# A change to a kernel

A Trainium2 kernel in raw Bass. Each change is traced through the code before it is run; then its result is given, and at the end why.

## The inputs

The reference program's inputs, by name, type and shape:

~~~text
x: float32 [4, 512, 256]
ctx_1024: float32 [4, 512, 256]
g_xattn: float32 [2]
g_ffn: float32 [2]
L0_xattn_wq: float32 [256, 256]
L0_xattn_bq: float32 [256]
L0_xattn_wk: float32 [256, 256]
L0_xattn_bk: float32 [256]
L0_xattn_wv: float32 [256, 256]
L0_xattn_bv: float32 [256]
L0_xattn_wo: float32 [256, 256]
L0_xattn_bo: float32 [256]
L0_xattn_pos_bias: float32 [512, 512]
L0_xattn_gamma: float32 [256]
L0_xattn_beta: float32 [256]
L0_xattn_w1: float32 [256, 1024]
L0_xattn_b1: float32 [1024]
L0_xattn_w2: float32 [1024, 256]
L0_xattn_b2: float32 [256]
L0_ffn_w_router: float32 [8, 256]
L0_ffn_w1_stack: float32 [8, 256, 256]
L0_ffn_w2_stack: float32 [8, 256, 256]
L0_ffn_ws1: float32 [512, 256]
L0_ffn_ws2: float32 [256, 512]
L1_xattn_Wq: float32 [256, 256]
L1_xattn_Wk: float32 [256, 256]
L1_xattn_Wv: float32 [256, 256]
L1_xattn_gru_wih: float32 [768, 256]
L1_xattn_gru_whh: float32 [768, 256]
L1_xattn_gru_bih: float32 [768]
L1_xattn_gru_bhh: float32 [768]
L1_xattn_slot_norm_w: float32 [256]
L1_xattn_input_norm_w: float32 [256]
L1_ffn_router_w: float32 [8, 256]
L1_ffn_gate_w: float32 [8, 256, 512]
L1_ffn_gate_b: float32 [8, 512]
L1_ffn_up_w: float32 [8, 256, 512]
L1_ffn_up_b: float32 [8, 512]
L1_ffn_down_w: float32 [8, 512, 256]
L1_ffn_down_b: float32 [8, 256]
~~~

## The kernel

This version passes the check below. Parts that the changes do not touch are left out, as marked.

~~~python
from contextlib import ExitStack
import numpy as np
import concourse.bass as bass
from concourse import mybir
from concourse.alu_op_type import AluOpType as ALU
P = 128
F32 = mybir.dt.float32
F32R = mybir.dt.float32r
BF16 = mybir.dt.bfloat16
I32 = mybir.dt.int32
U32 = mybir.dt.uint32
ACT = mybir.ActivationFunctionType
AX = mybir.AxisListType.X
B, T, D = 4, 512, 256
# ... lines 15 to 17 left out
HC = H // P
BAND = 64
E = 8
FS = 512
SC = FS // P
F1 = 256
F2 = 512
G = 256
CAP = B * T + G
NG = B * T * 2 // G + E
XROWS = E * CAP + 2 * G
ITERS = 3
# ... lines 30 to 39 stand in the diff
COLS = {}
for _name, _n in (("bq", C), ("bk", C), ("bv", C), ("gamma", C), ("beta", C), ("b1", HC), ("w_in", C), ("w_slot", C),
                  ("bih", 3 * C), ("bhh", 3 * C), ("gate_b", E * F2 // P), ("up_b", E * F2 // P)):
    _at = sum(n for _, n in COLS.values())
    COLS[_name] = (_at, _n)
NCOLS = sum(n for _, n in COLS.values())
ROWS = {"bo": 0, "gamma": D, "beta": 2 * D, "b2": 3 * D, "g": 4 * D}
NROWS = 4 * D + 4
def build(nc, x, ctx_in, cols, rows, wq, wk, wv, wo, pos_bias, w1, w2, router1, m1_w1, m1_w2, ws1, ws2,
          Wq, Wk, Wv, wih, whh, router2, gate_w, up_w, down_w, down_b, out):
    top = ExitStack()
    with top:
        def sb(name, shape, dt=F32, where=None):
            return (where or top).enter_context(nc.sbuf_tensor(name, shape, dt))
        sems = {}
        def sem(name):
            if name not in sems:
                sems[name] = top.enter_context(nc.semaphore(name))
            return sems[name]
        x_base = nc.dram_tensor("x_base", (2, B, T, D), F32, kind="Internal").ap()
        routed = [nc.dram_tensor(f"routed{m}", (XROWS, D), F32, kind="Internal").ap() for m in range(2)]
        outputs = nc.dram_tensor("outputs", (NG * G, D), F32, kind="Internal").ap()
        PS = top.enter_context(nc.psum_tensor("PS", [P, 8, 512], F32))
# ... lines 63 to 65 left out
        ones_bf = sb("ones_bf", [P, P], BF16)
        zeros = sb("zeros", [P, G // P, D])
# ... lines 68 to 76 left out
        ebase = sb("ebase", [P, E])
        iota_g = sb("iota_g", [P, 32])
        rw = [sb(f"rw{m}", [P, C, E], F32R) for m in range(4)]
        dest = [sb(f"dest{m}", [P, B, TT, 2], I32) for m in range(2)]
        share = [sb(f"share{m}", [P, B, TT, 2]) for m in range(2)]
        carry = sb("carry", [P, TT + 1, E])
        expert_of = sb("expert_of", [P, B, TT, 2])
        source = sb("source", [P, B, TT, 2], I32)
        table = [sb(f"table{m}", [1, 64], I32) for m in range(2)]
        tfi = sb("tfi", [P, 2, E], I32)
        two = range(2)
        X = [sb(f"X{h}", [P, TT, D]) for h in two]
        EMB = [sb(f"EMB{h}", [P, TT, D]) for h in two]
        S0 = [sb(f"S0{h}", [P, C, T]) for h in two]
        S1 = [sb(f"S1{h}", [P, TT, D]) for h in two]
        S2 = [sb(f"S2{h}", [P, TT, D]) for h in two]
        HB = [sb(f"HB{h}", [P, HC, T]) for h in two]
        RT = [sb(f"RT{h}", [P, 2, C, T], F32R) for h in two]
        st6 = [sb(f"st6{h}", [P, TT, 6]) for h in two]
        mv = [sb(f"mv{h}", [P, TT, 2]) for h in two]
        ve = [sb(f"ve{h}", [P, TT]) for h in two]
        rstd = [sb(f"rstd{h}", [P, TT]) for h in two]
        kb = [sb(f"kb{h}", [P, 2, C]) for h in two]
        RTM = [sb(f"RTM{h}", [P, 8, TT, E]) for h in two]
        rix = [sb(f"rix{h}", [P, TT, E], U32) for h in two]
        rbf = [sb(f"rbf{h}", [P, 2, TT, E], BF16) for h in two]
# ... lines 103 to 117 left out
        def bank(h, k):
            return PS[:, 4 * h + k, :]
        def banks(h, k, n=2):
            return PS[:, 4 * h + k:4 * h + k + n, :]
# ... lines 122 to 141 left out
        moe = [Moe(), Moe()]
        def moe_buffers(m, f):
            w = moe[m]
# ... lines 145 to 148 left out
            w.raw = sb(f"raw{m}", [P, w.cols], F32, st)
            w.split = [sb(f"split{m}{i}", [P, 2, w.cols], F32R, st) for i in two]
            w.xg = sb(f"xg{m}", [P, G // P, D], F32, st)
            w.xt = sb(f"xt{m}", [P, 2, C, G], F32R, st)
            w.act = sb(f"act{m}", [P, 2, w.ups, G], F32, st)
            w.h = sb(f"h{m}", [P, w.fc, G], F32, st)
            w.hs = sb(f"hs{m}", [P, 2, w.fc, G], F32R, st)
            w.y = sb(f"y{m}", [P, G // P, D], F32, st)
# ... lines 157 to 164 left out
        KK = [sb(f"KK{h}", [P, 2, C, T], F32R, part_c) for h in two]
        HT = [sb(f"HT{h}", [P, C, T], F32, part_c) for h in two]
        HTS = [sb(f"HTS{h}", [P, 2, C, T], F32R, part_c) for h in two]
        VP = [sb(f"VP{h}", [P, TT, D + 4], F32, part_c) for h in two]
        SM = [sb(f"SM{h}", [P, 5, TT], F32, part_c) for h in two]
        gbias = sb("gbias", [P, 3 * C], F32, part_c)
        raw_wih = HB[0][:, 0:3, :].rearrange("p a b -> p (a b)").rearrange("p (c o) -> p c o", c=C)
        raw_wv = HB[0][:, 3, :].rearrange("p (c o) -> p c o", c=C)
        raw_whh = HB[1][:, 0:3, :].rearrange("p a b -> p (a b)").rearrange("p (c o) -> p c o", c=C)
        raw_q = HB[1][:, 3, :].rearrange("p (c o) -> p c o", c=C)
        raw_k = HB[1][:, 4, :].rearrange("p (c o) -> p c o", c=C)
        rows_h = [HB[h][:, 4:8, :].rearrange("p a b -> p (a b)").rearrange("p (k j d) -> p k j d", k=2, d=D) for h in two]
        def gate_slot(h, d, k):
            if d == 0:
                return HB[h][:, 4 + k]
            return (S1[h][:, 0:2].rearrange("p j d -> p (j d)"), S1[h][:, 2:4].rearrange("p j d -> p (j d)"), S0[h][:, 0], S0[h][:, 1])[k]
        part_c.close()
        moe_buffers(1, F2)
        DB = sb("DB", [P, E, D], F32, part_m[1])
        hbg = sb("hbg", [P, E * F2 // P], F32, part_m[1])
        part_m[1].close()
        pairs = [(pair, 2 * pair + h, h) for pair in range(PAIRS) for h in two]
        of_pair = [[(n, h) for p_, n, h in pairs if p_ == pair] for pair in range(PAIRS)]
        def stages_a(engine):
            for pair in range(PAIRS):
# ... lines 190 to 196 stand in the diff
            return n // 2 * 2 * (ITERS + 1) + 2 * it + n % 2 + 1
        def slot_lo_count(n, it):
            return n // 2 * 2 * ITERS + 2 * it + n % 2 + 1
        slot_hi_count = slot_lo_count
        def up_weights(m, w, u, c, f):
            at = (u * C + c) * w.fc * P + f * P
            return slice(at, at + P)
        def down_weights(m, w, f):
            at = w.ups * C * w.fc * P + f * D
            return slice(at, at + D)
        def expert_sources(m, e):
            srcs = (m1_w1, m1_w2) if m == 0 else (gate_w, up_w, down_w)
            at = 0
            for src in srcs:
                ap = src[e].rearrange("(c p) o -> p c o", p=P)
                n = ap.shape[1] * ap.shape[2]
                yield ap, at, n
                at += n
        def bounds(eng, m, e):
            return (eng.value_load(table[m][0:1, e:e + 1], min_val=0, max_val=NG - 1),
                    eng.value_load(table[m][0:1, E + e:E + e + 1], min_val=1, max_val=NG))
        def counted(eng, m):
            eng.wait_ge(sem(f"m{m}_table"), 1)
        def moe_end(eng, m, total):
            for name, value in (("xg", 16 * (total + 2)), ("turned", total + 1), ("xhi", total + 1), ("xlo", total + 1),
# ... lines 222 to 238 stand in the diff
                sp.dma_start(routed[m][bass.ds(r, G), :].rearrange("(a p) d -> p a d", p=P), zeros[:]).then_inc(sem(f"filled{m}"), 16)
            sp.wait_ge(sem(f"filled{m}"), 16 * (2 + E))
            sp.wait_ge(sem("outputs_filled"), 48)
            for h in two:
                sp.wait_ge(sem(f"scattered{h}"), 16 * 2 * TT * PAIRS * (m + 1))
            group_in(0)
# ... lines 245 to 252 stand in the diff
                    sp.wait_ge(sem(f"m{m}_turned"), t + 2)
                    group_in(t + 2)
                    counted(sp, m)
# ... lines 256 to 274 stand in the diff
                act.wait_ge(sem(f"m{m}_turned"), n)
                act.activation(w.xt[:, 0], PS[:, 4, :].rearrange("p (c g) -> p c g", c=C), ACT.Copy).then_inc(sem(f"m{m}_xhi"), 1)
            x_hi(1)
            for e in range(E):
                lo, hi = bounds(act, m, e)
                with act.Fori(lo, hi) as t:
                    for f in range(w.fc):
                        act.wait_ge(sem(f"m{m}_up"), t * w.fc + f + 1)
                        if m == 0:
                            act.activation(w.act[:, f % 2, 0], PS[:, f, 0:G], ACT.Relu).then_inc(sem(f"m{m}_act"), 1)
                        else:
                            b = e * w.fc + f
                            act.activation(w.act[:, f % 2, 0], PS[:, f, 0:G], ACT.Tanh, bias=hbg[:, b:b + 1], scale=0.5)
                            act.activation(w.act[:, f % 2, 1], PS[:, f, 0:G], ACT.Identity, bias=hbg[:, b:b + 1], scale=0.5).then_inc(sem(f"m{m}_act"), 1)
# ... lines 289 to 296 left out
        def moe_dve(dve, m):
            w = moe[m]
            def x_lo(n):
                dve.wait_ge(sem(f"m{m}_xhi"), n)
                dve.tensor_tensor(w.xt[:, 1], PS[:, 4, :].rearrange("p (c g) -> p c g", c=C), w.xt[:, 0].bitcast(F32),
                                  ALU.subtract).then_inc(sem(f"m{m}_xlo"), 1)
            x_lo(1)
            for e in range(E):
                lo, hi = bounds(dve, m, e)
                with dve.Fori(lo, hi) as t:
                    for f in range(w.fc):
                        dve.wait_ge(sem(f"m{m}_act"), t * w.fc + f + 1)
                        a = w.act[:, f % 2]
                        if m == 0:
                            dve.scalar_tensor_tensor(out=w.h[:, f], in0=PS[:, f, 0:G], scalar=0.0, in1=a[:, 0],
                                                     op0=ALU.max, op1=ALU.mult).then_inc(sem(f"m{m}_h"), 1)
                        else:
# ... lines 314 to 316 left out
                            dve.scalar_tensor_tensor(out=w.h[:, f], in0=PS[:, f, G:2 * G], scalar=col("up_b", e * w.fc + f),
                                                     in1=a[:, 0], op0=ALU.add, op1=ALU.mult).then_inc(sem(f"m{m}_h"), 1)
                        if f:
                            dve.wait_ge(sem(f"m{m}_hhi"), t * w.fc + f)
                            dve.tensor_tensor(w.hs[:, 1, f - 1], w.h[:, f - 1], w.hs[:, 0, f - 1].bitcast(F32), ALU.subtract).then_inc(sem(f"m{m}_hlo"), 1)
                    dve.wait_ge(sem(f"m{m}_hhi"), t * w.fc + w.fc)
                    dve.tensor_tensor(w.hs[:, 1, w.fc - 1], w.h[:, w.fc - 1], w.hs[:, 0, w.fc - 1].bitcast(F32), ALU.subtract).then_inc(sem(f"m{m}_hlo"), 1)
                    x_lo(t + 2)
                    dve.wait_ge(sem(f"m{m}_down"), t + 1)
                    dve.wait_ge(sem(f"m{m}_yout"), 16 * t + 1)
                    if m == 0:
                        dve.tensor_copy(w.y[:], PS[:, 5:7, 0:D]).then_inc(sem(f"m{m}_y"), 1)
                    else:
                        dve.tensor_tensor(w.y[:], PS[:, 5:7, 0:D], DB[:, e].unsqueeze(1).to_broadcast([P, G // P, D]),
                                          ALU.add).then_inc(sem(f"m{m}_y"), 1)
            moe_end(dve, m, hi)
        def moe_pe(pe, m):
            w = moe[m]
            def turn_rows(n):
                pe.wait_ge(sem(f"m{m}_xg"), 16 * n)
                for c in range(C):
                    for a in range(G // P):
                        ins = pe.transpose(PS[:, 4, c * G + a * P:c * G + (a + 1) * P], w.xg[:, a, c * P:(c + 1) * P], ident[:])
                ins.then_inc(sem(f"m{m}_turned"), 1)
            turn_rows(1)
            for e in range(E):
                s = w.split[e % 2]
                pe.wait_ge(sem(f"m{m}_lo"), e + 1)
                lo, hi = bounds(pe, m, e)
                with pe.Fori(lo, hi) as t:
                    pe.wait_ge(sem(f"m{m}_xlo"), t + 1)
                    for f in range(w.fc):
                        for u in range(w.ups):
                            for c in range(C):
                                at = up_weights(m, w, u, c, f)
                                ins = product(pe, PS[:, f, u * G:(u + 1) * G], (s[:, 0, at], s[:, 1, at]),
# ... lines 353 to 355 left out
                    pe.wait_ge(sem(f"m{m}_y"), t + 1)
                    for f in range(w.fc):
                        pe.wait_ge(sem(f"m{m}_hlo"), t * w.fc + f + 1)
                        at = down_weights(m, w, f)
                        for a in range(G // P):
                            tok = slice(a * P, (a + 1) * P)
                            ins = product(pe, PS[:, 5 + a, 0:D], (w.hs[:, 0, f, tok], w.hs[:, 1, f, tok]), (s[:, 0, at], s[:, 1, at]),
                                          f == 0, f == w.fc - 1)
                    ins.then_inc(sem(f"m{m}_down"), 1)
            if m == 0:
                moe_end(pe, m, hi)
# ... lines 367 to 383 stand in the diff
            chained()
            step(dve.tensor_copy(tf[:, 2, 0:1], tf[:, 1, 0:1]))
            for e in range(1, E):
                chained()
                step(dve.tensor_tensor(tf[:, 2, e:e + 1], tf[:, 2, e - 1:e], tf[:, 1, e:e + 1], ALU.add))
            chained()
            step(dve.tensor_tensor(tf[:, 3, 0:E], tf[:, 2, 0:E], tf[:, 1, 0:E], ALU.subtract))
            shape = [P, 32, E]
            past = tf[:, 4].rearrange("p (t e) -> p t e", e=E)
            step(dve.tensor_tensor(past, iota_g[:].unsqueeze(2).to_broadcast(shape), tf[:, 2, 0:E].unsqueeze(1).to_broadcast(shape), ALU.is_ge))
            chained()
            step(dve.tensor_reduce(tf[:, 5, 0:32], past, AX, ALU.add))
            step(dve.tensor_tensor(tf[:, 6].rearrange("p (t e) -> p t e", e=E), past, tf[:, 1, 0:E].unsqueeze(1).to_broadcast(shape), ALU.mult))
            chained()
            step(dve.tensor_reduce(tf[:, 5, 32:64], tf[:, 6].rearrange("p (t e) -> p t e", e=E), AX, ALU.add))
            chained()
            step(dve.tensor_tensor(tf[:, 5, 64:96], iota_g[:], tf[:, 5, 32:64], ALU.subtract))
            step(dve.tensor_scalar(tf[:, 5, 0:32], tf[:, 5, 0:32], float(CAP), None, ALU.mult))
            chained()
            step(dve.scalar_tensor_tensor(out=tf[:, 5, 96:128], in0=tf[:, 5, 64:96], scalar=float(G), in1=tf[:, 5, 0:32], op0=ALU.mult, op1=ALU.add))
            chained()
            step(dve.tensor_copy(table[m][:, 2 * E + 32:3 * E + 32], tf[0:1, 7, 0:E]))
            step(dve.tensor_copy(table[m][:, 0:E], tf[0:1, 3, 0:E]))
            step(dve.tensor_copy(table[m][:, E:2 * E], tf[0:1, 2, 0:E]))
            dve.tensor_copy(table[m][:, 2 * E:2 * E + 32], tf[0:1, 5, 96:128]).then_inc(sem(f"m{m}_table"), 1)
            step(dve.scalar_tensor_tensor(out=tf[:, 0, 0:E], in0=tf[:, 3, 0:E], scalar=float(G), in1=ebase[:], op0=ALU.mult, op1=ALU.subtract))
            which = tf[:, 4].rearrange("p (q e) -> p q e", e=E)
            shape = [P, B * TT * 2, E]
            step(dve.tensor_tensor(which, iota_e[:].unsqueeze(1).to_broadcast(shape),
                                   expert_of[:].rearrange("p n j k -> p (n j k)").unsqueeze(2).to_broadcast(shape), ALU.is_equal))
            chained()
            step(dve.tensor_tensor(which, which, tf[:, 0, 0:E].unsqueeze(1).to_broadcast(shape), ALU.mult))
            chained()
            step(dve.tensor_reduce(tf[:, 1, 0:B * TT * 2], which, AX, ALU.add))
            chained()
            dve.tensor_tensor(source[:].rearrange("p n j k -> p (n j k)"), tf[:, 1, 0:B * TT * 2],
                              dest[m][:].rearrange("p n j k -> p (n j k)"), ALU.add).then_inc(sem("source"), 1)
        block = top.enter_context(nc.Block())
        @block.sync
        def _(sp):
# ... lines 424 to 430 left out
            def load_residual(n, h):
                if n >= 2:
                    sp.wait_ge(sem(f"x_out{h}"), 16 * (n // 2))
                sp.dma_start(X[h][:], x[n].rearrange("(j p) d -> p j d", p=P)).then_inc(sem(f"x_in{h}"), 16)
            load_next(0)
            for k, src in enumerate((wq, wk, wv)):
                sp.dma_start(HB[1][:, k].rearrange("p (c o) -> p c o", c=C), src.rearrange("(c p) o -> p c o", p=P)).then_inc(sem("w3_in"), 16)
# ... lines 438 to 443 left out
            sp.dma_start(WO[:], wo.rearrange("(c p) o -> p c o", p=P)).then_inc(sem("wplain_in"), 16)
            sp.dma_start(W2[:], w2.rearrange("(c p) o -> p c o", p=P)).then_inc(sem("wplain_in"), 16)
            sp.dma_start(WS2[:], ws2.rearrange("(c p) o -> p c o", p=P)).then_inc(sem("wplain_in"), 16)
            sp.wait_ge(sem("pool_c"), 1)
            for m in two:
                for k in range(2):
                    sp.dma_start(routed[m][E * CAP + k * G:E * CAP + (k + 1) * G].rearrange("(a p) d -> p a d", p=P), zeros[:])\
                      .then_inc(sem(f"filled{m}"), 16)
            for k in range(3):
                sp.dma_start(outputs.rearrange("(k p q a) d -> k p q (a d)", k=3, p=P, a=G // P)[k],
                             zeros[:].rearrange("p a d -> p (a d)").unsqueeze(1).to_broadcast([P, NG // 3, G // P * D]))\
# ... lines 455 to 460 stand in the diff
                elif stage == "down":
                    sp.wait_ge(sem("batch_a"), n + 1)
# ... lines 463 to 473 stand in the diff
                        sp.wait_ge(sem("batch_c"), n - 1)
                        sp.wait_ge(sem(f"x_out{h}"), 16 * (PAIRS + pair))
                        sp.wait_ge(sem("dest"), B + n - 1)
# ... lines 477 to 490 stand in the diff
                        sp.wait_ge(sem(f"x_out{h}"), 16 * (2 * PAIRS + pair))
                    sp.dma_start(X[h][:], x_base[1, n].rearrange("(j p) d -> p j d", p=P)).then_inc(sem(f"x_in{h}"), 16)
                for n, h in of_pair[pair]:
                    sp.wait_ge(sem("combined"), B + n + 1)
                    sp.dma_start(out[n].rearrange("(j p) d -> p j d", p=P), X[h][:]).then_inc(sem(f"x_out{h}"), 16)
            for h in two:
                sp.wait_ge(sem(f"x_out{h}"), 16 * 3 * PAIRS)
        @block.gpsimd
        def _(pool):
            pool.memset(zeros[:], 0.0).then_inc(sem("pool_c"), 1)
            pool.memset(ident[:], 0.0).then_inc(sem("pool_c"), 1)
            pool.memset(ones[:], 1.0).then_inc(sem("pool_c"), 1)
            pool.memset(minus_half[:], -0.5).then_inc(sem("pool_c"), 1)
            pool.memset(ones_bf[:], 1.0).then_inc(sem("pool_c"), 1)
            pool.memset(carry[:], 0.0).then_inc(sem("pool_c"), 1)
            pool.iota(iota_e[:], pattern=[[1, E]], base=0, channel_multiplier=0, allow_small_or_imprecise_dtypes=True).then_inc(sem("pool_c"), 1)
            pool.iota(ebase[:], pattern=[[CAP, E]], base=0, channel_multiplier=0, allow_small_or_imprecise_dtypes=True).then_inc(sem("pool_c"), 1)
# ... lines 508 to 511 left out
            pool.affine_select(out=tri[:], in_=ones_bf[:], compare_op=ALU.is_gt, fill=0.0, base=0,
# ... lines 513 to 519 left out
            def scatter(m, n, h):
                pool.wait_ge(sem("dest"), m * B + n + 1)
                for j in range(TT):
                    for kk in range(2):
                        pool.indirect_dma_start(out=routed[m], out_offset=bass.IndirectOffsetOnAxis(ap=dest[m][:, n, j, kk:kk + 1], axis=0),
                                                in_=S2[h][:, j], in_offset=None).then_inc(sem(f"scattered{h}"), 16)
            for h in two:
# ... lines 527 to 537 left out
            raw_r = [HB[1][:, 7, m * C * E:(m + 1) * C * E].rearrange("p (c o) -> p c o", c=C) for m in two]
            split = [(raw_r[0], rw[0][:], rw[1][:]), (raw_r[1], rw[2][:], rw[3][:]),
                     (raw_w1, W1[:, 0], W1[:, 1]), (raw_ws1, WS1[:, 0], WS1[:, 1])]
            for raw, hi, lo in split:
                pool.tensor_copy(hi, raw).then_inc(sem("pool_c"), 1)
            for k, (raw, hi, lo) in enumerate(split):
                pool.wait_ge(sem("pool_c"), 13 + k + 1)
                pool.tensor_tensor(lo, raw, hi.bitcast(F32), ALU.subtract).then_inc(sem("w1_split"), 1)
            for stage, n, h in stages_a("pool"):
                if stage == "in":
                    power(h)
                elif stage == "turn":
                    pool.wait_ge(sem("inT_ps"), n + 1)
                    pool.tensor_tensor(EMB[h][:], EMB[h][:], tiles(row("bo")), ALU.add).then_inc(sem("embo"), 1)
                elif stage == "attn":
                    power(h)
                elif stage == "aT":
                    pool.wait_ge(sem("r_norm"), n + 1)
                    if n == 0:
                        after(pool, "be1")
                    pool.tensor_tensor(S1[h][:], S2[h][:], tiles(row("gamma")), ALU.mult).then_inc(sem("atok"), 1)
                    pool.wait_ge(sem("atok"), 2 * n + 1)
                    pool.tensor_tensor(S1[h][:], S1[h][:], tiles(bb[:]), ALU.add).then_inc(sem("atok"), 1)
                    pool.wait_ge(sem(f"x_in{h}"), 16 * (n // 2 + 1))
                    pool.tensor_tensor(X[h][:], X[h][:], tiles(be1[:]), ALU.add).then_inc(sem("xbeta"), 1)
                elif stage == "ffn":
                    power(h)
# ... lines 565 to 571 stand in the diff
            moe_pool(pool, 0)
            def gather(m, n, h):
                for j in range(TT):
                    for kk in range(2):
                        pool.indirect_dma_start(out=rows_h[h][:, kk, j], out_offset=None, in_=outputs,
                                                in_offset=bass.IndirectOffsetOnAxis(ap=source[:, n, j, kk:kk + 1], axis=0))\
                            .then_inc(sem(f"rows{h}"), 16)
            def all_stored(m):
                pool.wait_ge(sem("source"), m + 1)
                total = pool.value_load(table[m][0:1, 2 * E - 1:2 * E], min_val=1, max_val=NG)
                moe_end(pool, m, total)
            pool.wait_ge(sem("cw_hi"), 48)
            pool.wait_ge(sem("cw_raw"), 80)
            pool.tensor_tensor(VW[:, 1], raw_wv, VW[:, 0].bitcast(F32), ALU.subtract).then_inc(sem("cw_lo"), 1)
            all_stored(0)
            for pair in range(PAIRS):
                for n, h in of_pair[pair]:
                    if n == 1:
                        after(pool, "gt_ps")
                    if pair:
                        pool.wait_ge(sem("batch_c"), n - 1)
                    gather(0, n, h)
                    power(h)
                    power(h)
                if pair == 0:
                    pool.tensor_tensor(WIH[:, 1], raw_wih, WIH[:, 0].bitcast(F32), ALU.subtract).then_inc(sem("cw_lo"), 1)
                    pool.tensor_tensor(WHH[:, 1], raw_whh, WHH[:, 0].bitcast(F32), ALU.subtract).then_inc(sem("cw_lo"), 1)
                for steps in slot_steps[pair * ITERS:(pair + 1) * ITERS]:
                    for q, it, n, h in steps:
                        power(h)
                    for q, it, n, h in steps:
                        for d in range(C):
                            pool.wait_ge(sem("n_gate"), C * q + d + 1)
# ... lines 605 to 613 stand in the diff
                for n, h in of_pair[pair]:
                    if pair:
                        pool.wait_ge(sem("combined"), B + n - 1)
                    gather(1, n, h)
        @block.scalar
        def _(act):
            for m in two:
                act.sem_inc(sem(f"m{m}_y"), 1)
                act.sem_inc(sem(f"m{m}_yout"), 1)
            act.wait_ge(sem("const_in"), 32)
            once(act.activation(tanh_g[:], rowv[:, ROWS["g"]:ROWS["g"] + 4], ACT.Tanh), "tanh_g")
            once(act.activation(hbq[:], col("bq", 0, C), ACT.Copy, scale=0.5), "hbq")
            act.wait_ge(sem("w3_in"), 48)
            raw = HB[1][:, 0:3, :]
            once(act.activation(W3[:, 0].rearrange("p w c o -> p w (c o)"), raw, ACT.Copy), "w3_hi")
            def turned_hi(m, n, h):
                act.wait_ge(sem("xnT_ps"), m * B + n + 1)
                act.activation(RT[h][:, 0], banks(h, 2), ACT.Copy).then_inc(sem("xnT_hi"), 1)
            def route_exp(m, n, h):
                act.wait_ge(sem("rt_sub"), m * B + n + 1)
                act.activation(RTM[h][:, 1], RTM[h][:, 0], ACT.Exp).then_inc(sem("rt_exp"), 1)
            for stage, n, h in stages_a("act"):
# ... lines 636 to 638 left out
                elif stage == "qk":
# ... lines 640 to 656 left out
                elif stage == "v":
                    act.wait_ge(sem("ek_ps"), n + 1)
                    act.activation(HB[h][:, 0:2], banks(h, 2), ACT.Copy).then_inc(sem("ek"), 1)
                elif stage == "aT":
# ... lines 661 to 665 left out
                elif stage == "hid":
# ... lines 667 to 669 left out
                elif stage == "xnT":
                    turned_hi(0, n, h)
                elif stage == "logits":
                    route_exp(0, n, h)
                elif stage == "up":
# ... lines 675 to 679 left out
            act.wait_ge(sem("m0_table"), 1)
            moe_act(act, 0)
            after(act, "gt_ps")
            once(act.activation(GT[:, 0], PS[:, 7, :].rearrange("p (c o) -> p c o", c=C), ACT.Copy), "gt_hi")
            for pair in range(PAIRS):
                for n, h in of_pair[pair]:
                    act.wait_ge(sem("inT_ps"), B + n + 1)
# ... lines 687 to 690 left out
                    act.wait_ge(sem("aT_ps"), B + n + 1)
                    act.activation(HT[h][:], banks(h, 2), ACT.Copy).then_inc(sem("slot_new"), 1)
                    act.activation(HTS[h][:, 0], banks(h, 2), ACT.Copy).then_inc(sem("slot_hi"), 1)
                for n, h in of_pair[pair]:
                    act.wait_ge(sem("kk_ps"), n + 1)
                    act.wait_ge(sem("inT_lo"), B + n + 1)
# ... lines 697 to 700 left out
                    act.wait_ge(sem("v_ps"), B + n + 1)
# ... lines 702 to 742 left out
            act.wait_ge(sem("m1_table"), 1)
# ... lines 744 to 747 left out
        def _(dve):
            k = [0]
            def step(ins):
                k[0] += 1
                ins.then_inc(sem("dve_step"), 1)
# ... lines 753 to 755 left out
            def normalise(h, src, dst, eps, final):
                for j in range(TT):
                    ins = dve.bn_stats(st6[h][:, j], src[:, j])
# ... lines 759 to 767 left out
                for j in range(TT):
                    ins = dve.tensor_scalar(dst[:, j], src[:, j], mv[h][:, j, 0:1], rstd[h][:, j:j + 1], ALU.subtract, ALU.mult)
                final(ins)
            def lo_part(h, ps, name):
                dve.tensor_tensor(RT[h][:, 1], ps, RT[h][:, 0].bitcast(F32), ALU.subtract).then_inc(sem(name), 1)
            def choose(m, n, h, eps, gate):
                R = RTM[h]
                lg = bank(h, 0)[:, 0:TT * E].rearrange("p (j e) -> p j e", e=E)
                q = m * B + n
# ... lines 777 to 779 left out
                dve.tensor_tensor(R[:, 0], lg, R[:, 7, :, 0:1].to_broadcast([P, TT, E]), ALU.subtract).then_inc(sem("rt_sub"), 1)
# ... lines 781 to 806 left out
                step(dve.tensor_copy(rbf[h][:, 0], R[:, 6]))
# ... lines 808 to 810 left out
                dve.tensor_copy(rbf[h][:, 1], carry[:, 0:TT]).then_inc(sem("chosen"), 1)
# ... lines 812 to 818 left out
            def place(m, n, h):
                R = RTM[h]
                q = m * B + n
                dve.wait_ge(sem("rank_ps"), q + 1)
                rank = bank(h, 1)[:, 0:TT * E].rearrange("p (j e) -> p j e", e=E)
                step(dve.tensor_tensor(R[:, 0], rank, ebase[:].unsqueeze(1).to_broadcast([P, TT, E]), ALU.add))
# ... lines 825 to 830 left out
                dve.tensor_copy(dest[m][:, n], R[:, 3, :, 0:2]).then_inc(sem("dest"), 1)
            def turned_lo(m, n, h):
                dve.wait_ge(sem("xnT_hi"), m * B + n + 1)
# ... lines 834 to 843 left out
            for h in two:
                embed(h, h)
            after(dve, "w3_hi")
            once(dve.tensor_tensor(W3[:, 1].rearrange("p w c o -> p w (c o)"), HB[1][:, 0:3, :],
                                   W3[:, 0].rearrange("p w c o -> p w (c o)").bitcast(F32), ALU.subtract), "w3_split")
# ... lines 849 to 852 left out
            for stage, n, h in stages_a("dve"):
                if stage == "in":
                    embed(n, h)
                elif stage == "turn":
                    dve.wait_ge(sem("inT_hi"), n + 1)
                    lo_part(h, banks(h, 0), "inT_lo")
                elif stage == "qk":
# ... lines 860 to 871 left out
                    dve.tensor_tensor(kb[h][:, 1], col("bk", 0, C), kb[h][:, 0], ALU.subtract).then_inc(sem("kbias"), 1)
                    dve.wait_ge(sem("th"), n + 1)
                    step(dve.tensor_scalar(HB[h][:, 6:8], HB[h][:, 6:8], 0.5, 0.5, ALU.mult, ALU.add))
                elif stage == "v":
# ... lines 876 to 878 left out
                elif stage == "den":
                    dve.wait_ge(sem("den_ps"), n + 1)
                    step(dve.reciprocal(S0[h][:], banks(h, 2)))
                elif stage == "num":
# ... lines 883 to 890 left out
                elif stage == "attn":
# ... lines 892 to 900 left out
                elif stage == "aT":
                    for c in range(C):
                        dve.wait_ge(sem("aT"), C * n + c + 1)
                        dve.tensor_tensor(RT[h][:, 1, c], S0[h][:, c], RT[h][:, 0, c].bitcast(F32), ALU.subtract).then_inc(sem("aT_lo"), 1)
                elif stage == "hid":
# ... lines 906 to 908 left out
                elif stage == "ffn":
# ... lines 910 to 913 left out
                    normalise(h, S2[h], S1[h], 1e-5, step)
                    chained()
                    dve.wait_ge(sem("xbeta"), n + 1)
                    step(dve.tensor_tensor(S1[h][:], S1[h][:], tiles(g1[:]), ALU.mult))
                    chained()
                    step(dve.tensor_tensor(X[h][:], X[h][:], S1[h][:], ALU.add))
                    chained()
                    normalise(h, X[h], S2[h], 1e-5, lambda ins: ins.then_inc(sem("xn"), 1))
                elif stage == "xnT":
                    turned_lo(0, n, h)
                elif stage == "logits":
# ... lines 925 to 937 stand in the diff
                dve.wait_ge(sem(f"x_in{h}"), 16 * PAIRS + (32 * (n // 2 + 1) if m == 0 else 32 * PAIRS + 16 * (n // 2 + 1)))
                dve.wait_ge(sem(f"rows{h}"), 16 * 2 * TT * (m * PAIRS + n // 2 + 1))
                for kk in range(2):
                    for j in range(TT):
                        ins = dve.scalar_tensor_tensor(out=X[h][:, j], in0=rows_h[h][:, kk, j], scalar=share[m][:, n, j, kk:kk + 1],
                                                       in1=X[h][:, j], op0=ALU.mult, op1=ALU.add)
                        if kk == 1 and j == TT - 1:
                            ins.then_inc(sem("combined"), 1)
                        elif j == TT - 1:
                            step(ins)
                            chained()
            after(dve, "gt_hi")
            once(dve.tensor_tensor(GT[:, 1], PS[:, 7, :].rearrange("p (c o) -> p c o", c=C), GT[:, 0].bitcast(F32), ALU.subtract), "gt_lo")
# ... lines 951 to 954 left out
            for pair in range(PAIRS):
# ... lines 956 to 978 left out
                for n, h in of_pair[pair]:
                    dve.wait_ge(sem("inT_hi"), B + n + 1)
                    dve.tensor_tensor(RT[h][:, 1], S0[h][:], RT[h][:, 0].bitcast(F32), ALU.subtract).then_inc(sem("inT_lo"), 1)
                    dve.wait_ge(sem("slot_hi"), slot_hi_count(n, 0))
                    dve.tensor_tensor(HTS[h][:, 1], banks(h, 2), HTS[h][:, 0].bitcast(F32), ALU.subtract).then_inc(sem("slot_lo"), 1)
                for n, h in of_pair[pair]:
                    dve.wait_ge(sem("kk_hi"), n + 1)
                    dve.tensor_tensor(KK[h][:, 1], S0[h][:], KK[h][:, 0].bitcast(F32), ALU.subtract).then_inc(sem("kk_lo"), 1)
                for steps in slot_steps[pair * ITERS:(pair + 1) * ITERS]:
# ... lines 988 to 998 left out
                    for q, it, n, h in steps:
                        dve.wait_ge(sem("sn_hi"), q + 1)
                        dve.tensor_tensor(RT[h][:, 1], S0[h][:], RT[h][:, 0].bitcast(F32), ALU.subtract).then_inc(sem("sn_lo"), 1)
# ... lines 1002 to 1043 left out
                    if steps[0][1] < ITERS - 1:
                        for q, it, n, h in steps:
                            dve.wait_ge(sem("slot_hi"), slot_hi_count(n, it + 1))
                            dve.tensor_tensor(HTS[h][:, 1], HT[h][:], HTS[h][:, 0].bitcast(F32), ALU.subtract).then_inc(sem("slot_lo"), 1)
                for n, h in of_pair[pair]:
# ... lines 1049 to 1052 left out
                    normalise(h, X[h], S2[h], 1e-5, lambda ins: ins.then_inc(sem("batch_c"), 1))
# ... lines 1054 to 1059 left out
            table_dve(dve, 1, step, chained)
            dve.wait_ge(sem("m1_table"), 1)
            dve.wait_ge(sem("db_in"), 16)
            moe_dve(dve, 1)
            for pair in range(PAIRS):
# ... lines 1065 to 1067 left out
        def _(pe):
            def turn(h, k, src, name):
                for c in range(C):
                    for j in range(TT):
                        ins = pe.transpose(bank(h, k + c)[:, j * P:(j + 1) * P], src[:, j, c * P:(c + 1) * P], ident[:])
                ins.then_inc(sem(name), 1)
            def parts(t, *at):
                return tuple(t[(slice(None), i) + at] for i in two)
# ... lines 1076 to 1078 left out
            def logits(m, n, h):
                pe.wait_ge(sem("xnT_lo"), m * B + n + 1)
# ... lines 1081 to 1085 left out
            def ranks(m, n, h):
                pe.wait_ge(sem("chosen"), m * B + n + 1)
                pe.matmul(bank(h, 1)[:, 0:TT * E], tri[:], rbf[h][:, 0].rearrange("p j e -> p (j e)"), start=True, stop=False)
                pe.matmul(bank(h, 1)[:, 0:TT * E], ones_bf[:], rbf[h][:, 1].rearrange("p j e -> p (j e)"), start=False, stop=True)\
                  .then_inc(sem("rank_ps"), 1)
            pe.wait_ge(sem("pool_c"), 11)
            for stage, n, h in stages_a("pe"):
                if stage == "turn":
                    pe.wait_ge(sem("emb"), n + 1)
                    if n >= 2:
                        pe.wait_ge(sem("dest"), n - 1)
                    turn(h, 0, EMB[h], "inT_ps")
                elif stage == "qk":
# ... lines 1099 to 1118 left out
                elif stage == "v":
# ... lines 1120 to 1130 left out
                elif stage in ("den", "num"):
# ... lines 1132 to 1134 left out
                    b, src = (2, 0) if stage == "den" else (0, 2)
                    w = HB[h][:, src:src + 2].rearrange("p b (a d) -> p (b a) d", d=D)
# ... lines 1137 to 1140 left out
                elif stage == "attn":
# ... lines 1142 to 1148 left out
                elif stage == "aT":
                    pe.wait_ge(sem("r_norm"), n + 1)
                    turn(h, 2, S2[h], "aT_ps")
                elif stage == "hid":
# ... lines 1153 to 1159 left out
                elif stage == "ffn":
# ... lines 1161 to 1165 left out
                    ins.then_inc(sem("ffn_ps"), 1)
                elif stage == "xnT":
                    turn_xn(0, n, h, "xn")
                elif stage == "logits":
                    logits(0, n, h)
                elif stage == "up":
                    for f in range(SC):
                        if f >= 2:
                            pe.wait_ge(sem("sh_relu"), SC * n + f - 1)
                        for c in range(C):
                            ins = product(pe, bank(h, 2 + f % 2), parts(WS1, c, slice(f * P, (f + 1) * P)), parts(RT[h], c), c == 0, c == C - 1)
# ... lines 1177 to 1189 stand in the diff
            for c in range(C):
                for o in range(C):
                    ins = pe.matmul(PS[:, 7, c * D:(c + 1) * D], raw_k[:, o, c * P:(c + 1) * P], raw_q[:, o], start=o == 0, stop=o == C - 1)
            once(ins, "gt_ps")
            for pair in range(PAIRS):
                for n, h in of_pair[pair]:
                    if n == 1:
                        after(pe, "gt_lo")
                    pe.wait_ge(sem("slot0"), n + 1)
                    turn(h, 2, S1[h], "aT_ps")
                    pe.wait_ge(sem("pn"), n + 1)
                    turn(h, 0, S2[h], "inT_ps")
                for n, h in of_pair[pair]:
                    after(pe, "gt_lo")
                    pe.wait_ge(sem("inT_lo"), B + n + 1)
# ... lines 1205 to 1214 left out
                for steps in slot_steps[pair * ITERS:(pair + 1) * ITERS]:
# ... lines 1216 to 1241 left out
                    for q, it, n, h in steps:
# ... lines 1243 to 1247 left out
                        for d in range(C):
                            g = C * q + d
                            def gates(b, terms, name):
                                if d:
                                    pe.wait_ge(sem(name), g)
                                k = [(w, o, src, c) for w, o, src in terms for c in range(C)]
                                for i, (w, o, src, c) in enumerate(k):
                                    ins = product(pe, bank(h, b), parts(w, c, slice(o * P, (o + 1) * P)), parts(src, c), i == 0, i == len(k) - 1)
# ... lines 1256 to 1266 left out
                for n, h in of_pair[pair]:
                    turn_xn(1, n, h, "batch_c")
# ... lines 1269 to 1272 left out
            table_pe(pe, 1)
            pe.wait_ge(sem("m1_table"), 1)
            moe_pe(pe, 1)
def lay_out(inputs):
# ... lines 1277 to 1284 left out
    assert [n for n, _ in names] == list(COLS)
    return {
# ... lines 1287 to 1294 left out
        "Wq": a["L1_xattn_Wq"], "Wk": a["L1_xattn_Wk"], "Wv": c(a["L1_xattn_Wv"].T),
        "wih": c(a["L1_xattn_gru_wih"].T), "whh": c(a["L1_xattn_gru_whh"].T), "router2": c(a["L1_ffn_router_w"].T),
        "gate_w": a["L1_ffn_gate_w"], "up_w": a["L1_ffn_up_w"], "down_w": a["L1_ffn_down_w"], "down_b": a["L1_ffn_down_b"],
    }
def program(nc, arrays):
    aps = {name: nc.dram_tensor(name, v.shape, mybir.dt.from_np(v.dtype), kind="ExternalInput").ap()
           for name, v in arrays.items()}
    build(nc, out=nc.dram_tensor("out", (B, T, D), F32, kind="ExternalOutput").ap(), **aps)
# ... lines 1303 to 1310 left out
~~~

## The check

Each version is built for the chip and then run in the instruction-level simulator with its race detector on. The run must end, and the outputs must be finite and agree with the reference within bounds. A version can fail by a data race, a semaphore race, a deadlock, NaN or inf, wrong values, a read of memory that it has not written, or a refusal by the build. The simulator fills memory that was never written with NaN and refuses most reads of bytes that still belong to an earlier tile. The race detector takes semaphore waits and drains, with what follows from them, as order. Queue order serves between TensorE's matmuls and transposes, except in the row-tile case below; on another engine it does not order a compute instruction's write after an earlier compute instruction's read, whatever the distance. It also counts as data races, when nothing orders them, two engines on one PSUM bank and 32-partition quadrant, reads included; two matmuls from different row tiles of one tiling mode into one bank and quadrant; and two Pool instructions in which different Q7 cores both read or both write the same 16 partitions, the cores being counted from each operand's start partition. A wait on an engine's compute instruction covers its earlier compute instructions. Most reads of SBUF or PSUM bytes last written under another tensor's name are refused, padding included.

## Change 1, to the kernel above

~~~diff
--- before.py
+++ after.py
@@ -30,10 +30,10 @@
 PAIRS = B // 2
 ORDER_A = {
     "pe": "turn0 turn1 qk0 qk1 v0 v1 den0 num0 den1 attn0 num1 attn1 aT0 hid0 aT1 hid1 ffn0 ffn1 "
-          "xnT0 logits0 up0 xnT1 logits1 rank0 up1 rank1 down0 down1",
+          "xnT0 logits0 up0 xnT1 logits1 rank0 up1 rank1 table1 down0 down1",
     "act": "turn0 turn1 qk0 qk1 v0 v1 aT0 hid0 aT1 hid1 xnT0 up0 xnT1 logits0 logits1 up1",
     "dve": "turn0 turn1 qk0 qk1 v0 v1 den0 num0 den1 attn0 num1 aT0 attn1 hid0 aT1 hid1 ffn0 xnT0 ffn1 "
-           "xnT1 logits0 rank0 logits1 rank1 in0 down0 in1 down1",
+           "xnT1 logits0 rank0 logits1 rank1 in0 table1 down0 in1 down1",
     "pool": "turn0 turn1 attn0 attn1 aT0 aT1 ffn0 ffn1 in0 down0 in1 down1",
     "sp": "in0 in1 down0 down1",
 }
@@ -190,7 +190,7 @@
                 for item in ORDER_A[engine].split():
                     stage, h = item[:-1], int(item[-1])
                     n = 2 * (pair + (stage == "in")) + h
-                    if n < B:
+                    if n < B and (stage != "table" or n == B - 1):
                         yield stage, n, h
         slot_steps = [[((pair * ITERS + it) * 2 + h, it, n, h) for n, h in of_pair[pair]] for pair in range(PAIRS) for it in range(ITERS)]
         def slot_count(n, it):
@@ -222,17 +222,22 @@
                                 ("down", total), ("y", total + 1), ("yout", 16 * total + 1)):
                 eng.wait_ge(sem(f"m{m}_{name}"), value)
                 eng.sem_inc(sem("passed"), 1)
-        def moe_sp(sp, m):
+        def raw_in(sp, m, e):
             w = moe[m]
-            def raw_in(e):
-                if e:
-                    sp.wait_ge(sem(f"m{m}_lo"), e)
-                for ap, at, n in expert_sources(m, e):
-                    sp.dma_start(w.raw[:, at:at + n].rearrange("p (c o) -> p c o", c=ap.shape[1]), ap).then_inc(sem(f"m{m}_raw"), 16)
+            if e:
+                sp.wait_ge(sem(f"m{m}_lo"), e)
+            for ap, at, n in expert_sources(m, e):
+                sp.dma_start(w.raw[:, at:at + n].rearrange("p (c o) -> p c o", c=ap.shape[1]), ap).then_inc(sem(f"m{m}_raw"), 16)
+        def attention_weights(sp):
+            for h in two:
+                sp.wait_ge(sem(f"x_out{h}"), 16 * PAIRS)
+            for dst, src in ((raw_wv, Wv), (raw_q, Wq), (raw_k, Wk), (raw_wih, wih), (raw_whh, whh)):
+                sp.dma_start(dst, src.rearrange("(c p) o -> p c o", p=P)).then_inc(sem("cw_raw"), 16)
+        def moe_sp(sp, m, more):
+            w = moe[m]
             def group_in(t):
                 r = sp.value_load(table[m][0:1, bass.ds(t + 2 * E, 1)], min_val=0, max_val=XROWS - G)
                 sp.dma_start(w.xg[:], routed[m][bass.ds(r, G), :].rearrange("(a p) d -> p a d", p=P)).then_inc(sem(f"m{m}_xg"), 16)
-            raw_in(0)
             sp.wait_ge(sem(f"m{m}_table"), 1)
             for e in range(E):
                 r = sp.value_load(table[m][0:1, 2 * E + 32 + e:2 * E + 33 + e], min_val=0, max_val=XROWS - G)
@@ -245,8 +250,10 @@
             sp.wait_ge(sem(f"m{m}_turned"), 1)
             group_in(1)
             for e in range(E):
-                if e + 1 < E:
-                    raw_in(e + 1)
+                if e == 1:
+                    more(sp)
+                if 1 <= e < E - 1:
+                    raw_in(sp, m, e + 1)
                 lo, hi = bounds(sp, m, e)
                 with sp.Fori(lo, hi) as t:
                     counted(sp, m)
@@ -256,19 +263,25 @@
                     sp.wait_ge(sem(f"m{m}_y"), t + 2)
                     sp.dma_start(outputs[bass.ds(t * G, G), :].rearrange("(a p) d -> p a d", p=P), w.y[:]).then_inc(sem(f"m{m}_yout"), 16)
             moe_end(sp, m, hi)
+        def weights_hi(pool, m, e):
+            w = moe[m]
+            if e >= 2:
+                done = pool.value_load(table[m][0:1, e - 1:e], min_val=1, max_val=NG - 1)
+                counted(pool, m)
+                pool.wait_ge(sem(f"m{m}_down"), done)
+            for ap, at, n in expert_sources(m, e):
+                pool.dma_start(w.split[e % 2][:, 0, at:at + n].rearrange("p (c o) -> p c o", c=ap.shape[1]), ap).then_inc(sem(f"m{m}_hi{e % 2}"), 16)
+        def weights_lo(pool, m, e):
+            w = moe[m]
+            k = len(list(expert_sources(m, e)))
+            pool.wait_ge(sem(f"m{m}_hi{e % 2}"), 16 * k * (e // 2 + 1))
+            pool.wait_ge(sem(f"m{m}_raw"), 16 * k * (e + 1))
+            pool.tensor_tensor(w.split[e % 2][:, 1], w.raw[:], w.split[e % 2][:, 0].bitcast(F32), ALU.subtract).then_inc(sem(f"m{m}_lo"), 1)
         def moe_pool(pool, m):
-            w = moe[m]
-            for e in range(E):
-                if e >= 2:
-                    done = pool.value_load(table[m][0:1, e - 1:e], min_val=1, max_val=NG - 1)
-                    counted(pool, m)
-                    pool.wait_ge(sem(f"m{m}_down"), done)
-                for ap, at, n in expert_sources(m, e):
-                    pool.dma_start(w.split[e % 2][:, 0, at:at + n].rearrange("p (c o) -> p c o", c=ap.shape[1]), ap).then_inc(sem(f"m{m}_hi"), 16)
-                k = len(list(expert_sources(m, e)))
-                pool.wait_ge(sem(f"m{m}_hi"), 16 * k * (e + 1))
-                pool.wait_ge(sem(f"m{m}_raw"), 16 * k * (e + 1))
-                pool.tensor_tensor(w.split[e % 2][:, 1], w.raw[:], w.split[e % 2][:, 0].bitcast(F32), ALU.subtract).then_inc(sem(f"m{m}_lo"), 1)
+            pool.wait_ge(sem(f"m{m}_table"), 1)
+            for e in range(2, E):
+                weights_hi(pool, m, e)
+                weights_lo(pool, m, e)
         def moe_act(act, m):
             w = moe[m]
             def x_hi(n):
@@ -367,17 +380,17 @@
         tf = HB[0][:, 4:8, :].rearrange("p a (b k) -> p (a b) k", k=32 * E)
         def table_pe(pe, m):
             pe.wait_ge(sem("total"), m + 1)
-            pe.matmul(PS[:, 7, 0:E], ones_bf[:], rbf[0][:, 0, 0], start=True, stop=True).then_inc(sem("count_ps"), 1)
+            pe.matmul(PS[:, 5, 2 * P:2 * P + E], ones_bf[:], rbf[0][:, 0, 0], start=True, stop=True).then_inc(sem("count_ps"), 1)
         def table_dve(dve, m, step, chained):
             dve.tensor_copy(rbf[0][:, 0, 0], carry[:, 0]).then_inc(sem("total"), 1)
             dve.wait_ge(sem("total"), m + 1)
             step(dve.memset(carry[:, 0], 0.0))
             dve.wait_ge(sem("count_ps"), m + 1)
-            step(dve.tensor_scalar(tfi[:, 0], PS[:, 7, 0:E], float(G - 1), None, ALU.add))
+            step(dve.tensor_scalar(tfi[:, 0], PS[:, 5, 2 * P:2 * P + E], float(G - 1), None, ALU.add))
             chained()
             step(dve.tensor_scalar(tfi[:, 1], tfi[:, 0], G.bit_length() - 1, None, ALU.logical_shift_right))
             chained()
-            step(dve.tensor_tensor(tf[:, 7, 0:E], PS[:, 7, 0:E], ebase[:], ALU.add))
+            step(dve.tensor_tensor(tf[:, 7, 0:E], PS[:, 5, 2 * P:2 * P + E], ebase[:], ALU.add))
             step(dve.tensor_copy(tf[:, 0, 0:E], tfi[:, 1]))
             chained()
             step(dve.tensor_scalar(tf[:, 1, 0:E], tf[:, 0, 0:E], 1.0, None, ALU.max))
@@ -455,6 +468,7 @@
                   .then_inc(sem("outputs_filled"), 16)
             for n in two:
                 load_residual(n, n)
+            raw_in(sp, 0, 0)
             for stage, n, h in stages_a("sp"):
                 if stage == "in":
                     load_next(n)
@@ -463,11 +477,9 @@
                     sp.dma_start(x_base[0, n].rearrange("(j p) d -> p j d", p=P), X[h][:]).then_inc(sem(f"x_out{h}"), 16)
                     if n + 2 < B:
                         load_residual(n + 2, h)
-            for h in two:
-                sp.wait_ge(sem(f"x_out{h}"), 16 * PAIRS)
-            for dst, src in ((raw_wv, Wv), (raw_q, Wq), (raw_k, Wk), (raw_wih, wih), (raw_whh, whh)):
-                sp.dma_start(dst, src.rearrange("(c p) o -> p c o", p=P)).then_inc(sem("cw_raw"), 16)
-            moe_sp(sp, 0)
+                    if n == 1:
+                        raw_in(sp, 0, 1)
+            moe_sp(sp, 0, attention_weights)
             for pair in range(PAIRS):
                 for n, h in of_pair[pair]:
                     if pair:
@@ -477,14 +489,15 @@
                     sp.dma_start(X[h][:], x_base[0, n].rearrange("(j p) d -> p j d", p=P)).then_inc(sem(f"x_in{h}"), 16)
                     sp.dma_start(S0[h][:].rearrange("p c t -> p (c t)").rearrange("p (j d) -> p j d", d=D),
                                  ctx_in[n].rearrange("(j p) d -> p j d", p=P)).then_inc(sem(f"x_in{h}"), 16)
+                if pair == PAIRS - 1:
+                    sp.wait_ge(sem("batch_c"), B)
+                    raw_in(sp, 1, 0)
                 for n, h in of_pair[pair]:
                     sp.wait_ge(sem("batch_c"), n + 1)
                     sp.dma_start(x_base[1, n].rearrange("(j p) d -> p j d", p=P), X[h][:]).then_inc(sem(f"x_out{h}"), 16)
-            for h in two:
-                sp.wait_ge(sem(f"x_out{h}"), 16 * 2 * PAIRS)
-            sp.wait_ge(sem("dest"), 2 * B)
             sp.dma_start(DB[:], down_b.rearrange("e d -> (e d)").partition_broadcast(P).rearrange("p (e d) -> p e d", d=D)).then_inc(sem("db_in"), 16)
-            moe_sp(sp, 1)
+            raw_in(sp, 1, 1)
+            moe_sp(sp, 1, lambda sp: None)
             for pair in range(PAIRS):
                 for n, h in of_pair[pair]:
                     if pair:
@@ -565,7 +578,9 @@
                     power(h)
                 elif stage == "down":
                     scatter(0, n, h)
-            pool.wait_ge(sem("m0_table"), 1)
+                    if n < 2:
+                        weights_hi(pool, 0, n)
+                        weights_lo(pool, 0, n)
             pool.wait_ge(sem("batch_a"), B)
             for dst, src in ((VW, Wv), (WIH, wih), (WHH, whh)):
                 pool.dma_start(dst[:, 0], src.rearrange("(c p) o -> p c o", p=P)).then_inc(sem("cw_hi"), 16)
@@ -605,9 +620,14 @@
                             pool.tensor_tensor(gate_slot(h, d, 0), HT[h][:, d], gate_slot(h, d, 3), ALU.subtract).then_inc(sem("h_minus_n"), 1)
                 for n, h in of_pair[pair]:
                     power(h)
+                if pair == PAIRS - 1:
+                    pool.wait_ge(sem("batch_c"), B)
+                    for e in range(2):
+                        weights_hi(pool, 1, e)
                 for n, h in of_pair[pair]:
                     scatter(1, n, h)
-            pool.wait_ge(sem("m1_table"), 1)
+            for e in range(2):
+                weights_lo(pool, 1, e)
             moe_pool(pool, 1)
             all_stored(1)
             for pair in range(PAIRS):
@@ -925,13 +945,14 @@
                     choose(0, n, h, 0.0, 2)
                 elif stage == "rank":
                     place(0, n, h)
+                elif stage == "table":
+                    table_dve(dve, 0, step, chained)
                 elif stage == "down":
                     dve.wait_ge(sem("shared_ps"), n + 1)
                     dve.scalar_tensor_tensor(out=X[h][:].rearrange("p j d -> p (j d)"), in0=banks(h, 2).rearrange("p b t -> p (b t)"),
                                              scalar=tanh_g[:, 2:3],
                                              in1=X[h][:].rearrange("p j d -> p (j d)"), op0=ALU.mult, op1=ALU.add)\
                        .then_inc(sem("batch_a"), 1)
-            table_dve(dve, 0, step, chained)
             dve.wait_ge(sem("m0_table"), 1)
             moe_dve(dve, 0)
             def combine(m, n, h):
@@ -1177,13 +1198,14 @@
                         ins.then_inc(sem("sh_ps"), 1)
                 elif stage == "rank":
                     ranks(0, n, h)
+                elif stage == "table":
+                    table_pe(pe, 0)
                 elif stage == "down":
                     pe.wait_ge(sem("sh_sq"), SC * (n + 1))
                     for j in range(TT):
                         for f in range(SC):
                             ins = pe.matmul(token_banks(h, 2)[:, j], HB[h][:, f, j * P:(j + 1) * P], WS2[:, f], start=f == 0, stop=f == SC - 1)
                     ins.then_inc(sem("shared_ps"), 1)
-            table_pe(pe, 0)
             pe.wait_ge(sem("m0_table"), 1)
             moe_pe(pe, 0)
             pe.wait_ge(sem("cw_raw"), 80)
~~~

### Trace

1. The diff in order.
   - `ORDER_A`: `table1` enters the pe list after `rank1` and the dve list after `in0`. `stages_a` yields it only for n = B-1 = 3.
   - `raw_in` leaves `moe_sp`. `attention_weights` now holds the two `x_out` waits and five loads into HB. `moe_sp` takes `more`, called at e == 1, and loads raw weights 2..7.
   - `moe_pool` splits into `weights_hi` and `weights_lo`. Semaphore `m{m}_hi` becomes `m{m}_hi0` and `m{m}_hi1`.
   - The count matmul and its reads move from PS bank 7 to bank 5, columns 256:264.
   - SP issues `raw_in(0,0)` and `raw_in(0,1)` during phase A, and `raw_in(1,0)` after `batch_c` >= 4. It drops `x_out` >= 16*2*PAIRS and `dest` >= 2*B before `moe_sp(1)`.
   - Pool issues experts 0 and 1 early for both m.
   - DVE and PE call the table functions as a stage.

2. Table stage order. For n = 3 the PE runs `rank1 table1 down0 down1`. `table_pe` waits `total` >= 1, which DVE posts in `table_dve` after `rank1`; both `in` items are empty for pair 1 (n = 4, 5). DVE then waits `count_ps` >= 1, which needs nothing from `down`. No cycle. Carry is final, since `choose(0,3)` comes before it on DVE and `total` comes from a copy of carry.

3. Bank 5. It is `bank(1,1)`, with the ranks of h = 1 in columns 0:32. Does the matmul meet DVE's rank read? `place(0,3,1)` precedes the `total` increment, and a wait on an engine's compute instruction covers its earlier compute instructions. `start=True` clears the written bits of the bank, but the rank group is finished. DVE may read PSUM, and fp32 reads at column 256 are aligned. `moe_pe` later writes `PS[:, 5, 0:D]`, but only after `hlo`, which DVE posts after its table reads. Bank 5 closes. The up and down stages of h = 1 use banks 6 and 7, so the count no longer has to share with them.

4. `tf` is `HB[0][:, 4:8]`, and `down0` for n = 2 reads `HB[0][:, f]` with f = 0..3. SC = 4, so the slices are disjoint. The ACT `up` destinations are left out; ACT issues `up0` before `logits0`, and DVE's `choose` depends on `rt_exp`, so ACT's `up0` writes come before `tf` in any case.

5. `moe_pe(0)` no longer inherits order after `batch_a` from the table. `turn_rows` writes bank 4, whose last DVE read (logits) precedes `m0_table`. Up writes banks 0 and 1 (fc = 2) after `m0_xlo`, posted by DVE after both `down` items. Down writes banks 5 and 6 after `hlo`, likewise. Closed.

6. Early weights for m = 0, k = 2 sources. `raw_in(0,0)` brings `m0_raw` to 32. Pool at `down0` n = 0 issues hi, waits `m0_hi0` >= 32 and `m0_raw` >= 32, and posts `m0_lo` = 1. At n = 1 Pool needs `m0_raw` >= 64. Does SP reach it? SP waits `batch_a` >= 2, which needs DVE's `in1`, which needs Pool's `in1`; Pool performs that before its `down1`. SP then sends `raw_in(0,1)` with `m0_lo` >= 1 already met. No deadlock. Middle trip e = 4: hi0 must reach 32*3 = 96, raw 160. Last trip e = 7: hi1 must reach 32*4 = 128, raw 256. `raw_in(e+1)` for e = 1..6 covers 2..7. Counts agree. Where the m = 0 buffers lie relative to phase A weights is in lines left out.

7. `attention_weights` writes `HB[0][:, 0:4]` and `HB[1][:, 0:5]` at e == 1, after `x_out{h}` >= 32. Those stores follow `batch_a`, which follows `shared_ps`, so the PE reads of HB are over. Consumers wait `cw_raw` >= 80. Closed.

8. Early weights for m = 1, k = 3. SP waits `batch_c` >= 4 before `raw_in(1,0)`; its X and S0 loads for that pair are already issued, so DVE can reach 4. Pool issues hi for e = 0, 1 into separate halves with separate semaphores (48 each), so no wait can be met by the other's increments. `weights_lo(1,0)` frees raw, then `raw_in(1,1)` follows with `m1_lo` >= 1. `DB` also comes after `batch_c` >= 4. The last uses of the part_c buffers lie in omitted lines.

9. The removed waits. `x_out{h}` counts: two phase A stores give 32, phase C pair 0 gives 48, phase C pair 1 gives 64. The 64 belongs to `sp.dma_start(x_base[1, n]..., X[h][:])` for n = 2, 3, which reads X[h]. Before the change SP waited for `16 * 2 * PAIRS` = 64. What waits for 64 now?
   - `moe_sp(sp, 1, lambda sp: None)`: the extra work is empty, while m = 0 passed `attention_weights` with its `x_out` waits. Inside, the waits are on `m1_*`, `filled`, `outputs_filled` and `scattered`.
   - After it, for pair 0 the `if pair:` is false, so `sp.wait_ge(sem(f"x_out{h}"), 16 * (2 * PAIRS + pair))` is not executed. The next instruction is `sp.dma_start(X[h][:], x_base[1, n]...)` with n = 0, 1, which writes X[h].
   - The first later wait is pair 1's 80, after this load is issued.

10. Could another edge cover it? The completion of the n = 2 store is visible only through `x_out0`. `combined` and `rows` concern DVE and Pool and come after the load. No printed wait outside SP names `x_out`. `dest` and `scattered` concern S2 and routed rows, not X. Both DMAs go out from SP, but the Trainium skill's DMA page says two DMAs through the same engine are not ordered for a kernel author and that the completion semaphore is the ordering available. The check likewise counts only semaphore waits and drains. The load of X[0] can therefore overwrite bytes the store of x_base[1,2] has not been ordered to have read, and likewise X[1] with n = 3. The long expert phase between them separates them in time but is no order.

11. DRAM side of the same load: x_base[1,0] was stored at `x_out0` = 48, and phase C pair 1 waited 16*(2+1) = 48. That part closes, so the fault is write-after-read on X[h] only.

12. Weighing. Table, banks, counts and prefetch handshakes close on printed lines; overlay of early-loaded buffers stays unseen and would also show as a race. The lost `x_out` >= 64 wait leaves two accesses to X[h] unordered on every schedule. The forecast is a data race reported by the detector.

Verdict before the run: it fails with a data race (chance of passing: 8 in 100).

### Result

The version passed the check.

## Why change 1 passed

A near version failed with a semaphore race:

~~~text
SemaphoreRace: Pool (I-2119) waits for semaphore $162 m1_hi >= 48, which can be met by Pool (I-2062) (incremented it to 16), Pool (I-2063) (incremented it to 32), Pool (I-2064) (incremented it to 48) and also by Pool (I-2065) (incremented it to 64), Pool (I-2066) (incremented it to 80), Pool (I-2067) (incremented it to 96): on hardware the wait may pass after either.
~~~

From that version to this one:

~~~diff
--- before.py
+++ after.py
@@ -271,9 +271,9 @@
                 pool.wait_ge(sem(f"m{m}_down"), done)
             for ap, at, n in expert_sources(m, e):
-                pool.dma_start(w.split[e % 2][:, 0, at:at + n].rearrange("p (c o) -> p c o", c=ap.shape[1]), ap).then_inc(sem(f"m{m}_hi"), 16)
+                pool.dma_start(w.split[e % 2][:, 0, at:at + n].rearrange("p (c o) -> p c o", c=ap.shape[1]), ap).then_inc(sem(f"m{m}_hi{e % 2}"), 16)
         def weights_lo(pool, m, e):
             w = moe[m]
             k = len(list(expert_sources(m, e)))
-            pool.wait_ge(sem(f"m{m}_hi"), 16 * k * (e + 1))
+            pool.wait_ge(sem(f"m{m}_hi{e % 2}"), 16 * k * (e // 2 + 1))
             pool.wait_ge(sem(f"m{m}_raw"), 16 * k * (e + 1))
             pool.tensor_tensor(w.split[e % 2][:, 1], w.raw[:], w.split[e % 2][:, 0].bitcast(F32), ALU.subtract).then_inc(sem(f"m{m}_lo"), 1)
~~~

The change most easily breaks where Pool calls `weights_hi(pool, 1, e)` for e = 0 and 1 before either `weights_lo`. Six loads are then in flight. In the near version all six incremented `m1_hi`, so `m1_hi >= 48` could be met by expert 0's increments (16, 32, 48) or by expert 1's (64, 80, 96), as the message states. With `m{m}_hi{e % 2}` and `16 * k * (e // 2 + 1)`, each wait of 48 has only its own three loads. Expert 2 reuses `m1_hi0` after the wait for 48. `m1_raw` stays single, because `raw_in(1, 1)` first waits `m1_lo` >= 1.

The dropped `x_out` >= 64 wait also holds. SP's stores read X[h]; SP's later `group_in` loads run on the same queue. `moe_end(sp, m, hi)` waits for `m1_xg` at `16 * (total + 2)` before X[h] is reloaded. The Trainium skill's DMA page says a later descriptor's completion guarantees that an earlier one on that queue and engine has finished reading. Both transfers have 128 partitions outermost, hence all 16 engines. The pass fits this; that the detector reasons so is likely, not shown. The later load of `x_base[1, 2]`, which needs the store's write, waits for `x_out0` >= 80. Inside `moe_sp(sp, 1, ...)` the `dest` wait is covered by `m1_table`, which DVE posts after its last `dest`. The `DB` load is issued before that wait and now has `batch_c` >= 4 before it.

On a chip. No chip run of this version is shown, and a pass in the simulator leaves that open.

The trace in hindsight. The forecast was wrong. Step 10 went wrong: "Both DMAs go out from SP, but the Trainium skill's DMA page says two DMAs through the same engine are not ordered". It applied the rule for data that an earlier DMA writes to a hazard where the earlier DMA only reads. The same passage guarantees the earlier read once a later descriptor completes.

Step 9 listed the `m1_*` waits but tested none of them as a completion of a later SP load. `moe_end` waits on `xg`, and its loads were issued after the X[h] stores. That would have closed the suspicion from the printed code.

Step 10 also says that the check "counts only semaphore waits and drains", which leaves out "with what follows from them". Step 11's "the fault is write-after-read on X[h] only" and step 12's "unordered on every schedule" fall with step 10. Step 12 left the overlay of the early-loaded buffers open, and the run reported no race there. Step 8 closed the split semaphores correctly, and the near version's message confirms that place. The numbers in steps 6, 8 and 11 (96, 160, 128, 256, 48 and 48) recount correctly.

To carry over. To carry over, first: when a wait on a store's own semaphore is removed before its SBUF source is overwritten, check whether a completed later DMA on the same queue and all the same SDMA engines already proves the read finished. When loads are hoisted so that two batches are in flight, check that every increment a wait does not count is ordered after that wait or after the increments it counts.
